# A change to a kernel

A Trainium2 kernel in raw Bass. Each change is traced through the code before it is run; then its result is given, and at the end why.

## The inputs

The reference program's inputs, by name, type and shape:

~~~text
x: float32 [3125, 64]
src: int32 [53125]
dst: int32 [53125]
edge_attr_16: float32 [53125, 16]
L0_gnn_W1: float32 [64, 64]
L0_gnn_b1: float32 [64]
L0_gnn_W2: float32 [64, 64]
L0_gnn_b2: float32 [64]
L0_gnn_gamma: float32 [64]
L0_gnn_beta: float32 [64]
L1_gnn_W1: float32 [64, 256]
L1_gnn_b1: float32 [256]
L1_gnn_W2: float32 [256, 256]
L1_gnn_b2: float32 [256]
L1_gnn_W3: float32 [256, 64]
L1_gnn_b3: float32 [64]
L2_gnn_enc_W: float32 [64, 64]
L2_gnn_enc_b: float32 [64]
L2_gnn_msg_W1: float32 [3, 144, 64]
L2_gnn_msg_b1: float32 [3, 64]
L2_gnn_msg_W2: float32 [3, 64, 64]
L2_gnn_msg_b2: float32 [3, 64]
L2_gnn_gru_Wih: float32 [3, 64, 192]
L2_gnn_gru_Whh: float32 [3, 64, 192]
L2_gnn_gru_bih: float32 [3, 192]
L2_gnn_gru_bhh: float32 [3, 192]
L2_gnn_ro_W1: float32 [64, 64]
L2_gnn_ro_b1: float32 [64]
L2_gnn_ro_W2: float32 [64, 64]
L2_gnn_ro_b2: float32 [64]
L3_gnn_W1: float32 [64, 64]
L3_gnn_a_src1: float32 [64]
L3_gnn_a_dst1: float32 [64]
L3_gnn_b1: float32 [64]
L3_gnn_W2: float32 [64, 64]
L3_gnn_a_src2: float32 [64]
L3_gnn_a_dst2: float32 [64]
L3_gnn_b2: float32 [64]
~~~

## The kernel

This version passes the check below. Parts that the changes do not touch are left out, as marked.

~~~python
from contextlib import ExitStack
import concourse.bass as bass
from concourse import mybir
F32 = mybir.dt.float32
I32 = mybir.dt.int32
I16 = mybir.dt.int16
BF16 = mybir.dt.bfloat16
ALU = mybir.AluOpType
ACT = mybir.ActivationFunctionType
AX = mybir.AxisListType
P = 128
N, E, D = 3125, 53125, 64
NT = -(-N // P)
NP = NT * P
COLS, GROUPS = 8, 4
SPAN = COLS * GROUPS
L = -(-E // P)
L = -(-L // SPAN) * SPAN
EP = P * L
NG = L // COLS
TRIPS = L // SPAN
RING, QRING, ERING = 8, 4, 4
W = D + 1
# ... lines 24 to 27 left out
CH = 512
NC = -(-NP // CH)
# ... lines 30 to 32 left out
NLAYER = 3
SKIP = 1 << 20
ZERO_W = L * D // NG
NQ = 6
NORM = [("std", "A"), ("norm", "V")]
PHASES = {
    "gin0": [("l0_carry", "V"), ("l0_T", "A"), ("l0_w1", "A"), ("l0_w2", "A"), ("l0_stats", "V")],
    "gin0_end": [("l0_bn", "A"), ("l0_back", "V")] + [("l0_" + n, w) for n, w in NORM],
    "gin1": [("l1_carry", "V"), ("l1_T", "A"), ("l1_w1a", "A"), ("l1_w1b", "A"), ("l1_w2a", "A"), ("l1_w2b", "A"),
# ... lines 42 to 44 left out
for _l in range(NLAYER):
    PHASES[f"gru{_l}"] = [(f"T{_l}", "A"), (f"agg{_l}", "A"), (f"rz{_l}", "A"),
                          (f"cell{_l}", "V"), (f"tanh{_l}", "A"), (f"state{_l}", "V")]
    PHASES[f"gru{_l}"] += ([(f"pq{_l + 1}", "V")] if _l < NLAYER - 1 else
# ... lines 49 to 55 left out
def wave(phase):
    names = [name for name, _ in PHASES[phase]]
    return [(names[k], step - k) for step in range(NC + len(names) - 1) for k in reversed(range(len(names)))
            if 0 <= step - k < NC]
ORDER = [item for phase in PHASES for item in wave(phase)]
# ... lines 61 to 91 left out
PASSES = ([Pass(0, HOT, lent=(1, 1, 1, 1)), Pass(1, HOT, fed=KEPT)]
          + [Pass(2 + l, HOT, fed=KEPT, lent=(2, 2, 1, 1)) for l in range(NLAYER)]
# ... lines 94 to 97 left out
BANKS_BEFORE = [sum(w.banks for w in PASSES[:k]) * TRIPS for k in range(len(PASSES) + 1)]
GATHERED = []
_seen = [0] * RING
for _k in range(len(PASSES)):
    for _g in range(NG):
        _s = (_k * NG + _g) % RING
# ... lines 104 to 113 left out
def slot_of(k, g):
    return (k * NG + g) % RING
def stores_before(k, g):
    return (k * NG + g) // RING
def tiles(c):
    return range(c * CH // P, min(NT, (c + 1) * CH // P))
# ... lines 120 to 123 left out
        self.eng, self.sem, self.n = eng, sem, 0
    def link(self, ins):
        ins.then_inc(self.sem, 1)
        self.n += 1
        self.eng.wait_ge(self.sem, self.n)
# ... lines 129 to 132 left out
def build(nc, a, out):
    with ExitStack() as ctx:
# ... lines 135 to 137 left out
        def sem(name):
            return ctx.enter_context(nc.semaphore(name))
# ... lines 140 to 142 left out
        qtab = [dram(f"qtab{l}", (NP, D)) for l in range(NLAYER)]
# ... lines 144 to 164 left out
        yN = nodes[:, 0:NT * W].rearrange("p (t d) -> p t d", t=NT)
# ... lines 166 to 178 left out
        q_row = sb("q_row", [P, NLAYER, D])
# ... lines 180 to 186 left out
        first = sb("first", [P, NT])
# ... lines 188 to 221 left out
        bn_chunk = sb("bn_chunk", [D, NC, 6])
# ... lines 223 to 233 left out
        w_pq = sb("w_pq", [P, NLAYER, 2 * D])
        w_e = sb("w_e", [P, NLAYER * D])
        w_e_parts = sb("w_e_parts", [P, 3, NLAYER * D], BF16)
        w_e_mix = sb("w_e_mix", [P, NLAYER * D], BF16)
        node_minus = sb("node_minus", [P, NT])
        b_pq = sb("b_pq", [P, NLAYER, 2 * D])
        w_m2 = sb("w_m2", [W, NLAYER, D])
        w_rz = sb("w_rz", [P, NLAYER, P])
        w_n = sb("w_n", [P, NLAYER, P])
        b_z, b_r = sb("b_z", [P, NLAYER, 2]), sb("b_r", [P, NLAYER, 2])
        b_n = sb("b_n", [P, NLAYER, 2])
# ... lines 245 to 279 left out
        dst_tail = ad_e[:].rearrange("p l o -> p (l o)")[:, 0:14].bitcast(I32)
        ps = ctx.enter_context(nc.psum_tensor("ps", [P, 8, 512], F32))
        src_in, edges_in, x_in, weights_in = sem("src_in"), sem("edges_in"), sem("x_in"), sem("weights_in")
        hot_src_in, hot_src_made, hot_src_out = sem("hot_src_in"), sem("hot_src_made"), sem("hot_src_out")
        consts_made = sem("consts_made")
        zero_made, zeros_out = sem("zero_made"), sem("zeros_out")
        rows_ready, rows_in, rows_used = sem("rows_ready"), sem("rows_in"), sem("rows_used")
        first_ready, first_out, first_in = sem("first_ready"), sem("first_out"), sem("first_in")
        prep_done = sem("prep_done")
        pens_ready, pens_turned = sem("pens_ready"), sem("pens_turned")
        lasts_ready, lasts_turned = sem("lasts_ready"), sem("lasts_turned")
        filled, done_a, done_v = sem("filled"), sem("done_a"), sem("done_v")
        vchain = sem("vchain")
        split_ready = sem("split_ready")
        src_hot_in = [sem(f"src_hot_in{s}") for s in range(2)]
        hot_ready, hot_used = sem("hot_ready"), sem("hot_used")
        hot_kept, hot_fed = ([sem(f"{name}{q}") for q in range(len(TILES))] for name in ("hot_kept", "hot_fed"))
        gap_made, lent_ready = sem("gap_made"), sem("lent_ready")
        ef_raw_in, ef_split, ef_mix_out = [sem(f"ef_raw_in{n}") for n in range(2)], sem("ef_split"), sem("ef_mix_out")
        w_e_split, w_e_in = sem("w_e_split"), sem("w_e_in")
        bank_done, evicted, parts_used = sem("bank_done"), sem("evicted"), sem("parts_used")
        gathered = [sem(f"gathered{s}") for s in range(RING)]
        slot_open = [sem(f"slot_open{s}") for s in range(RING)]
        q_in = [sem(f"q_in{s}") for s in range(QRING)]
        ef_in = [sem(f"ef_in{s}") for s in range(ERING)]
        hot_ef_in = sem("hot_ef_in")
        edge_product, edge_added = sem("edge_product"), sem("edge_added")
        edge_summed, clipped = sem("edge_summed"), sem("clipped")
        summed = sem("summed")
        gap_ready, weighted = sem("gap_ready"), sem("weighted")
        sums_in = [sem(f"sums_in{c}") for c in range(NC)]
        table_out, qtable_out = sem("table_out"), sem("qtable_out")
        q_scattered, q_row_in = sem("q_scattered"), sem("q_row_in")
        adtab_out, ad_scattered = sem("adtab_out"), sem("ad_scattered")
        ad_row_in, ad_in = sem("ad_row_in"), sem("ad_in")
        maxima_ready, maxima_turned = sem("maxima_ready"), sem("maxima_turned")
        carries_ready, carries_turned = sem("carries_ready"), sem("carries_turned")
# ... lines 317 to 323 stand in the diff
        def done(name, c):
            return (done_a if WHO[name] == "A" else done_v), DONE_AT[name, c]
        src_d, dst_d, x_d, ef_d = a["src"], a["dst"], a["x"], a["edge_attr_16"]
        FILL = lambda name, c: (filled, FILLED_AT[name, c])
        STATE = FM[1][D:P]
        pq = FM[6].rearrange("p (t d) -> p t d", t=NT)
        turned = FM[2][:, 0:3 * D]
        enc_wide = FM[2][:, 3 * D:3 * D + P]
        before_part = FM[7][:, 0:NT * W].rearrange("p (t d) -> p t d", d=W)
        def chunk_of(table, c):
            return table.rearrange("(t p) d -> p t d", p=P)[:, tiles(c).start:tiles(c).stop]
        def chunk(x, c, width=D):
            return x[:, tiles(c).start:tiles(c).stop, 0:width]
        def rows_of(k, g):
            return ringG[:, slot_of(k, g), 0:COLS * PASSES[k].width]
        def last_row_of(k):
            w = PASSES[k].width
            return rows_of(k, NG - 1)[:, (COLS - 1) * w:]
        def last_row_wide(k):
            return ringG[:, slot_of(k, NG - 1), (COLS - 1) * D:COLS * D + 1]
        ef_raw_d = ef_d.rearrange("f (h x) -> (f h) x", h=8)
        def ef_mix_d(k):
            return ef_mix[k * EF:(k + 1) * EF].rearrange("f (h x) -> (f h) x", h=8)
        sums_g = sums[0:EP].rearrange("(p l) d -> p (l d)", p=P)
        sums_wg = sums_w[0:EP].rearrange("(p l) d -> p (l d)", p=P)
        q_g = q_at_start.rearrange("(p l) d -> p (l d)", p=P)
        ad_g = ad_at_start.rearrange("(p l) d -> p (l d)", p=P)
        wih, whh = (a[f"L2_gnn_gru_W{n}"].rearrange("l k n -> k l n") for n in ("ih", "hh"))
        bih, bhh = (a[f"L2_gnn_gru_b{n}"].rearrange("l (g d) -> d l g", g=3) for n in ("ih", "hh"))
        weight_loads = [
            (w01[:], a["L0_gnn_W1"]), (w02[:], a["L0_gnn_W2"]),
            (c0[:, 0:1], a["L0_gnn_b1"].unsqueeze(1)), (c0[:, 1:2], a["L0_gnn_b2"].unsqueeze(1)),
            (c0[:, 2:3], a["L0_gnn_gamma"].unsqueeze(1)), (c0[:, 3:4], a["L0_gnn_beta"].unsqueeze(1)),
            (w11[:], a["L1_gnn_W1"]), (w12[:], a["L1_gnn_W2"].rearrange("(k p) n -> p k n", p=P)),
            (w13[:], a["L1_gnn_W3"].rearrange("(k p) n -> p k n", p=P)),
            (c1[:, 0:1], a["L1_gnn_b1"][0:P].unsqueeze(1)), (c1[:, 1:2], a["L1_gnn_b1"][P:HID].unsqueeze(1)),
# ... lines 360 to 374 left out
            (b_pq[:, :, D:2 * D], a["L2_gnn_msg_b1"].partition_broadcast(P)),
        ]
        for n in range(len(COMBOS)):
            weight_loads.append((w_e[n * EF:(n + 1) * EF].rearrange("k (l n) -> k l n", l=NLAYER),
# ... lines 379 to 392 left out
        def _(sp):
# ... lines 394 to 412 left out
            def load_edges(l, g):
                if g >= ERING:
                    sp.wait_ge(edge_product, l * NG + g - ERING + 1)
# ... lines 416 to 418 left out
            def load_hot_edges(l, i):
                k, way = 2 + l, PASSES[2 + l]
                if i:
                    sp.wait_ge(bank_done, BANKS_BEFORE[k] + i * way.banks)
                groups = ef_mix[:, i * SPAN * P:(i + 1) * SPAN * P].rearrange("r (j x) -> r j x", j=GROUPS)
                for h, js, n in way.places():
                    sp.dma_start(hot_features[:, n * P:(n + h * len(js)) * P].rearrange("r (j x) -> r j x", j=len(js)),
                                 groups[:, js[0]:js[-1] + 1, (COLS - h) * P:]).then_inc(hot_ef_in, 16)
            def load_starts(l, g):
                if g >= QRING:
                    sp.wait_ge(edge_summed, l * NG + g - QRING + 2)
                sp.dma_start(ringQ[:, g % QRING, :], q_g[:, g * COLS * D:(g + 1) * COLS * D]
                             ).then_inc(q_in[g % QRING], 16)
            def store_sums(k, g):
                w = PASSES[k].width
                sp.wait_ge(summed, k * NG + g + 1)
                sp.dma_start((sums_g if w == D else sums_wg)[:, g * COLS * w:(g + 1) * COLS * w], rows_of(k, g)
                             ).then_inc(slot_open[slot_of(k, g)], 16)
            def trip(k, i, l=None, after_first=None):
# ... lines 438 to 441 left out
                for j in range(GROUPS):
                    g = i * GROUPS + j
                    if l is not None:
                        if g + ERING < NG:
                            load_edges(l, g + ERING)
                        if g + QRING - 1 < NG and g:
                            load_starts(l, g + QRING - 1)
                    if k >= FIRST_FED and i + 2 < TRIPS:
                        feed_piece(k, i + 2, j)
                        if l is not None and j == GROUPS - 1:
# ... lines 452 to 455 left out
                    if after_first is not None and j == 0:
# ... lines 457 to 460 left out
            def feed_piece(k, i, q):
                way, m = PASSES[k], k * TRIPS + i
                if i == 0:
                    sp.wait_ge(bank_done, BANKS_BEFORE[k])
                elif q < len(TILES) - 1:
                    sp.wait_ge(hot_used, (len(TILES) - 1) * (m - 1) + q + 1)
                else:
                    sp.wait_ge(bank_done, BANKS_BEFORE[k] + i * way.banks)
# ... lines 469 to 495 left out
            sp.dma_start(first_d[0:NP].rearrange("(t p) o -> p (t o)", p=P), first[:]).then_inc(first_out, 16)
# ... lines 497 to 506 left out
            sp.wait_ge(w_e_split, 1)
            for k, (_, y) in enumerate(COMBOS):
                sp.dma_start(w_e_mix[k * EF:(k + 1) * EF], w_e_parts[k * EF:(k + 1) * EF, y]).then_inc(w_e_in, 16)
            next_sources(1)
            for c in range(NC):
# ... lines 512 to 525 left out
            for l in range(NLAYER):
# ... lines 527 to 529 left out
                for c in range(NC):
# ... lines 531 to 534 left out
                if l == 0:
                    sp.wait_ge(*FILL("enc", NC - 1))
# ... lines 537 to 545 left out
            for l in range(2):
                next_sources(5 + l)
                for c in range(NC):
# ... lines 549 to 558 left out
            for c in range(NC):
                sp.wait_ge(normed, c + 1)
                t = range(tiles(c).start, min(tiles(c).stop, full))
                if len(t):
                    sp.dma_start(out[t.start * P:t.stop * P].rearrange("(t p) d -> p t d", p=P),
                                 yN[:, t.start:t.stop, 0:D]).then_inc(out_done, 16)
            sp.dma_start(out[full * P:N], yN[0:N - full * P, full, 0:D]).then_inc(out_done, 16)
            sp.wait_ge(out_done, 16 * (-(-full * P // CH) + 1))
        @block.gpsimd
        def _(pool):
# ... lines 569 to 577 left out
            def gather_group(k, g):
                way, s, j = PASSES[k], slot_of(k, g), g % GROUPS
                table = x_d if k == 0 else tab[k][:, :]
                if stores_before(k, g):
                    pool.wait_ge(slot_open[s], 16 * stores_before(k, g))
                    pool.wait_ge(summed, k * NG + g - RING + 2)
# ... lines 584 to 587 left out
            def gather_pass(k):
                if k:
                    pool.wait_ge(table_out, 16 * NC * k)
                for g in range(NG):
                    gather_group(k, g)
            def gather_sums(k):
                for s in range(RING):
                    pool.wait_ge(slot_open[s], 16 * ((k + 1) * NG // RING + (s < (k + 1) * NG % RING)))
                source, width = (sums, D) if k < 5 else (sums_w, WG)
                for c in range(NC):
                    for t in tiles(c):
                        gather(gN[:, t, 0:width], source[:, :], end_i[:, t:t + 1]).then_inc(sums_in[c], 16)
# ... lines 600 to 609 left out
            pool.wait_ge(zeros_out, 16 * (NG + 3))
# ... lines 611 to 614 left out
            for l in range(NLAYER):
                for c in range(NC):
                    pool.wait_ge(*done(f"pq{l}", c))
                    for t in tiles(c):
                        scatter(q_at_start[:, :], start_i[:, t:t + 1], pq[:, t, D:]).then_inc(q_scattered, 16)
                pool.wait_ge(qtable_out, 16 * NC * (l + 1))
# ... lines 621 to 623 left out
            for l in range(2):
                if l:
                    pool.wait_ge(ad_in, 16 * l)
                for c in range(NC):
                    pool.wait_ge(*done(f"gh{l}", c))
                    for t in tiles(c):
                        scatter(ad_at_start[:, :], start_i[:, t:t + 1], adN[:, t, :]).then_inc(ad_scattered, 16)
                pool.wait_ge(adtab_out, 16 * NC * (l + 1))
# ... lines 632 to 635 left out
        def _(act):
            def evict(k, i, banks=None):
                way, m = PASSES[k], k * TRIPS + i
                banks = range(way.banks) if banks is None else banks
                if m and banks.start == 0:
                    act.wait_ge(parts_used, m)
                if i == 0 and 2 <= k < 5 and banks.start == 0:
                    act.wait_ge(q_scattered, 16 * NT * (k - 1))
                    act.wait_ge(qtable_out, 16 * NC * (k - 1))
                    act.wait_ge(table_out, 16 * NC * k)
                for b in banks:
                    n = min(2, way.u - 2 * b)
                    act.wait_ge(bank_done, BANKS_BEFORE[k] + i * way.banks + b + 1)
                    nc.scalar.copy(parts_of(way)[:, 2 * b:2 * b + n].rearrange("p u k d -> p u (k d)"),
                                   ps[:, b, :].rearrange("p (u x) -> p u x", u=2)[:, 0:n, 0:3 * way.width]
                                   ).then_inc(evicted, 1)
            gaps_made = [0]
            def make_lent(k, i, q):
# ... lines 654 to 656 left out
                if i == 0:
                    if q == 0 and k == 0:
                        act.wait_ge(split_ready, 1)
                    elif q == 0:
                        act.wait_ge(bank_done, BANKS_BEFORE[k])
                        act.wait_ge(*done(f"pq{k - 2}", NC - 1))
                elif q < len(TILES) - 1:
                    act.wait_ge(hot_used, (len(TILES) - 1) * (m - 1) + q + 1)
                else:
                    act.wait_ge(bank_done, BANKS_BEFORE[k] + i * way.banks)
# ... lines 667 to 676 left out
            def clip(l, g):
                act.wait_ge(edge_summed, l * NG + g + 1)
                nc.scalar.activation(rows_of(2 + l, g), rows_of(2 + l, g), ACT.Relu).then_inc(clipped, 1)
            def weigh(l, g):
                act.wait_ge(gap_ready, l * NG + g + 1)
                nc.scalar.activation(expo[:, g % 2], pair[:, g % 2], ACT.Exp).then_inc(weighted, 1)
                act.wait_ge(weighted, (l * NG + g) * (COLS + 2) + 1)
# ... lines 684 to 716 left out
            def run_wave(phase, work):
                for name, c in wave(phase):
                    if WHO[name] == "A":
                        if is_filled(name):
                            act.wait_ge(*FILL(name, c))
                        work[name](c, cols(c)).then_inc(done_a, 1)
            def bank(c, lo=0, hi=D):
                n = cols(c)
                return ps[lo:hi, c, 0:n.stop - n.start]
            def turn_to(array, rows=D):
                return lambda c, n: drain(array[0:rows, n], bank(c, 0, rows), ACT.Copy)
            def deviation(out_ap, squares):
                return nc.scalar.activation(out_ap, squares, ACT.Sqrt, bias=eps[:], scale=1.0 / D)
            def std(prev):
                def go(c, n):
                    act.wait_ge(*done(prev, c))
                    t = tiles(c)
                    return deviation(rstd[:, t.start:t.stop], stat[:, t.start:t.stop])
                return go
            def turned_banks(c, lo, hi):
                return ps[:, c, :].rearrange("p (t d) -> p t d", d=P)[:, 0:len(tiles(c)), lo:hi]
            def attention_table(c, n):
                nc.scalar.copy(chunk(gN, c, W), turned_banks(c, 0, W))
                nc.scalar.copy(chunk(adN, c, 2), turned_banks(c, W, WX))
                return nc.scalar.copy(chunk(yN, c), turned_banks(c, 1, W))
            act.sem_inc(evicted, OPEN)
# ... lines 743 to 757 left out
            act.wait_ge(prep_filled, 1)
            nc.scalar.copy(turned[:, 0:D], ps[:, 7, 0:D]).then_inc(prep_drained, 1)
            nc.scalar.copy(turned[0:D, D:3 * D], ps[0:D, 7, D:3 * D]).then_inc(prep_drained, 1)
            nc.scalar.activation(enc_wide[D:P], ident[D:P, :], ACT.Identity, bias=enc_b[D:P], scale=0.0
                                 ).then_inc(prep_drained, 1)
            act.wait_ge(prep_filled, 2)
            nc.scalar.copy(ew_pq[:], ps[0:D, 7, 3 * D:3 * D + P]).then_inc(prep_drained, 1)
# ... lines 765 to 767 left out
            run_wave("gin0", {
                "l0_T": turn_to(FM[0]),
                "l0_w1": lambda c, n: drain(FM[1][0:D, n], bank(c), ACT.Relu, c0[:, 0:1]),
                "l0_w2": lambda c, n: drain(FM[2][0:D, n], bank(c), ACT.Identity, c0[:, 1:2])})
# ... lines 772 to 774 left out
            run_wave("gin0_end", {
# ... lines 776 to 779 left out
            run_wave("gin1", {
                "l1_T": turn_to(FM[0]),
                "l1_w1a": lambda c, n: drain(FM[1][:, n], bank(c, 0, P), ACT.Relu, c1[:, 0:1]),
                "l1_w1b": lambda c, n: drain(FM[2][:, n], bank(c, 0, P), ACT.Relu, c1[:, 1:2]),
                "l1_w2a": lambda c, n: drain(FM[3][:, n], bank(c, 0, P), ACT.Relu, c1[:, 2:3]),
                "l1_w2b": lambda c, n: drain(FM[4][:, n], bank(c, 0, P), ACT.Relu, c1[:, 3:4]),
                "l1_std": std("l1_back"), "l2_T": turn_to(FM[0])})
            run_wave("enc", {"enc": lambda c, n: drain(STATE[:, n], bank(c, D, P), ACT.Identity, enc_b[D:P])})
            for l in range(NLAYER):
                act_pass(2 + l)
                def gates(c, n, l=l):
                    drain(FM[4][D:P, n], bank(c), ACT.Sigmoid, b_z[0:D, l, 0:1])
                    return drain(FM[3][D:P, n], bank(c, D, P), ACT.Sigmoid, b_r[D:P, l, 0:1])
# ... lines 793 to 795 left out
                run_wave(f"gru{l}", {
                    f"T{l}": turn_to(FM[0], W), f"agg{l}": lambda c, n: drain(FM[1][0:D, n], bank(c), ACT.Copy),
                    f"rz{l}": gates, f"tanh{l}": new_value,
                    "ro1": lambda c, n: drain(FM[2][0:W, n], bank(c, 0, W), ACT.Relu, c_ro[:, 0:1]),
                    "l2_std": std("l2_back"), "gT0": turn_to(FM[0]), "gh0": attention_table})
            for l in range(2):
# ... lines 802 to 804 left out
                def node_weights(c, n, l=l):
                    act.wait_ge(*done(f"gtop{l}", c))
                    t = tiles(c)
                    drain(gap3[:, t.start:t.stop], gap3[:, t.start:t.stop], ACT.Exp).then_inc(node_weighted, 1)
                    act.wait_ge(node_weighted, l * NC + c + 1)
# ... lines 810 to 813 left out
                run_wave(f"gat{l}", {
                    f"gexp{l}": node_weights,
                    "gT1": lambda c, n: drain(FM[0][0:D, n], bank(c), ACT.Relu, g_b0[:]), "gh1": attention_table})
# ... lines 817 to 819 left out
        def _(v):
# ... lines 821 to 826 left out
            def banked(c, width=D):
                return ps[:, c, :].rearrange("p (t d) -> p t d", d=P)[:, 0:len(tiles(c)), 0:width]
            def run_wave(phase, work):
                for name, c in wave(phase):
                    if WHO[name] == "V":
                        work[name](c).then_inc(done_v, 1)
                        v.wait_ge(*done(name, c))
# ... lines 834 to 842 left out
            def start_piece(k, i, q):
# ... lines 844 to 848 left out
                if i == 0:
                    if q == 0 and k:
                        v.wait_ge(bank_done, BANKS_BEFORE[k])
                    if q == 0 and k == 2:
                        v.wait_ge(*FILL("enc", NC - 1))
                elif q < len(TILES) - 1:
                    v.wait_ge(hot_used, (len(TILES) - 1) * (m - 1) + q + 1)
                else:
                    v.wait_ge(bank_done, BANKS_BEFORE[k] + i * way.banks)
# ... lines 858 to 870 left out
            def take_products(k, i):
                way, m, first_g = PASSES[k], k * TRIPS + i, i * GROUPS
                part, w, s0 = parts_of(way), way.width, slot_of(k, first_g)
                v.wait_ge(evicted, OPEN + BANKS_BEFORE[k] + (i + 1) * way.banks)
# ... lines 875 to 892 left out
            def pooled_trip(k, i, beside=None):
                take_products(k, i)
                ahead = i + 2 if i + 2 < TRIPS else None
                for j in range(GROUPS):
# ... lines 897 to 899 left out
                    v.wait_ge(gathered[s], 16 * GATHERED[k * NG + g])
                    for u in range(COLS):
                        if u == 0:
                            if g:
                                v.wait_ge(summed, k * NG + g)
# ... lines 905 to 909 left out
                        else:
                            ins.then_inc(summed, 1)
                        if ahead is not None:
# ... lines 913 to 916 left out
                    if beside is not None:
                        beside(j)
            def message_trip(l, i):
# ... lines 920 to 922 left out
                for j in range(GROUPS):
# ... lines 924 to 926 left out
                    after = ringQ[:, (g + 1) % QRING, :] if g + 1 < NG else None
                    v.wait_ge(gathered[s], 16 * GATHERED[k * NG + g])
                    v.wait_ge(edge_product, l * NG + g + 1)
                    n = PASSES[k].cold(j) * D
                    v.tensor_tensor(rows[:, 0:n], rows[:, 0:n], ps[:, EBANK + g % 2, 0:n], ALU.add).then_inc(edge_added, 1)
                    if after is not None:
                        v.wait_ge(q_in[(g + 1) % QRING], 16 * (l * (NG // QRING) + (g + 1) // QRING + 1))
                    if ahead is not None:
                        start_piece(k, ahead, j)
                    v.wait_ge(edge_added, l * NG + g + 1)
                    v.tensor_tensor(rows, rows, q, ALU.add).then_inc(edge_summed, 1)
                    row_done = q_done = None
                    for x in range(COLS + AHEAD):
                        if x < COLS and after is not None:
# ... lines 941 to 943 left out
                        if x < AHEAD:
                            if ahead is not None:
# ... lines 946 to 948 left out
                        if u == 0:
                            v.wait_ge(clipped, l * NG + g + 1)
# ... lines 951 to 955 left out
                        else:
                            ins.then_inc(summed, 1)
                        if ahead is not None:
                            make_tile(k, ahead, j, x)
                    v.wait_ge(summed, k * NG + g + 1)
                    if after is not None:
                        v.wait_ge(vchain, q_done)
            def attend_trip(l, i):
# ... lines 964 to 966 left out
                for j in range(GROUPS):
# ... lines 968 to 972 left out
                    v.wait_ge(gathered[s], 16 * GATHERED[k * NG + g])
# ... lines 974 to 980 left out
                    if ahead is not None:
# ... lines 982 to 985 left out
                    for u in range(COLS):
                        v.wait_ge(weighted, (l * NG + g) * (COLS + 2) + u + 3)
                        if u:
                            v.wait_ge(vchain, row_done)
                        elif g:
                            v.wait_ge(summed, k * NG + g)
# ... lines 992 to 996 left out
                        else:
                            ins.then_inc(summed, 1)
                        if ahead is not None and u % 2 == 0:
# ... lines 1000 to 1005 left out
            def spread(c):
                t, y, sq = tiles(c), chunk(yN, c), chunk(gN, c)
                link(v.tensor_tensor(sq, y, y, ALU.mult))
                return v.tensor_reduce(stat[:, t.start:t.stop], sq, AX.X, ALU.add)
            def norm(prefix, dst):
                def go(c):
                    t = tiles(c)
# ... lines 1013 to 1015 left out
                    return v.tensor_tensor(chunk(dst, c), chunk(yN, c), wide(r), ALU.mult)
                return go
            def back(name):
                def go(c):
                    v.wait_ge(*FILL(name, c))
                    link(v.tensor_tensor(chunk(yN, c), chunk(xN, c), banked(c), ALU.add))
                    return spread(c)
                return go
            def node_sums(name, k, extra):
                def go(c):
                    v.wait_ge(sums_in[c], 16 * len(tiles(c)) * (k + 1))
                    v.wait_ge(*FILL(name, c))
                    link(v.tensor_tensor(chunk(yN, c), chunk(gN, c), banked(c), ALU.add))
                    return extra(c)
                return go
            def add_x(c):
                return v.tensor_tensor(chunk(yN, c), chunk(yN, c), chunk(xN, c), ALU.add)
            def message_table(l):
                def go(c):
                    v.wait_ge(*FILL(f"pq{l}", c))
                    return v.tensor_tensor(chunk(pq, c, P), banked(c, P), b_pq[:, l, :].unsqueeze(1).to_broadcast(
                        [P, len(tiles(c)), P]), ALU.add)
# ... lines 1038 to 1041 left out
            link(v.memset(b_pq[:, :, 0:D], 0.0))
# ... lines 1043 to 1097 left out
            v.scalar_tensor_tensor(first[:], edge_row[:], float(L), count[:], ALU.mult, ALU.add
                                   ).then_inc(first_ready, 1)
            v.wait_ge(pens_turned, 1)
            link(v.tensor_copy(pen_row[:, 0:P], ps[0:1, 7, 0:P]))
            v.tensor_scalar(last_row[:], pen_row[:, 1:P + 1], -1.0, None, ALU.is_lt).then_inc(lasts_ready, 1)
            v.wait_ge(lasts_turned, 1)
            link(v.tensor_copy(last_of[:], ps[:, 7, 0:1]))
            v.wait_ge(weights_in, 16 * len(weight_loads))
            link(v.tensor_scalar(centre[:], ident[0:D, 0:D], -1.0 / D, None, ALU.add))
            link(v.tensor_copy(gwx[:, :, 1:W], gw[:]))
            mean_out(w13[:])
            mean_out(b13[:])
            mean_out(ro2[:].unsqueeze(1))
            mean_out(gwx[:, 1:2, 1:W])
            mean_out(g_b1[:].unsqueeze(1))
            link(v.tensor_tensor(b_z[0:D, :, 0], b_z[0:D, :, 0], b_z[0:D, :, 1], ALU.add))
            link(v.tensor_tensor(b_r[D:P, :, 0], b_r[D:P, :, 0], b_r[D:P, :, 1], ALU.add))
            link(v.tensor_copy(w_e_parts[:, 0], w_e[:]))
            link(v.tensor_tensor(w_e[:], w_e[:], w_e_parts[:, 0], ALU.subtract))
            link(v.tensor_copy(w_e_parts[:, 1], w_e[:]))
            v.tensor_tensor(w_e_parts[:, 2], w_e[:], w_e_parts[:, 1], ALU.subtract).then_inc(w_e_split, 1)
            pooled_trip(0, 10)
            v.wait_ge(first_in, 48)
            link(v.tensor_tensor(has[:], nxt[:], first[:], ALU.is_gt))
            link(v.tensor_tensor(deg[:], nxt[:], first[:], ALU.subtract))
            link(v.tensor_scalar(no_edge[:], has[:], BIG, -BIG, ALU.mult, ALU.add))
            link(v.tensor_scalar(tmp[:], nxt[:], -1.0 - EP, None, ALU.add))
            link(v.tensor_tensor(tmp[:], tmp[:], has[:], ALU.mult))
            link(v.tensor_scalar(tmp[:], tmp[:], float(EP), None, ALU.add))
            link(v.tensor_copy(end_i[:], tmp[:]))
            link(v.tensor_scalar(tmp[:], has[:], float(-SKIP), float(SKIP), ALU.mult, ALU.add))
            link(v.tensor_tensor(tmp[:], tmp[:], first[:], ALU.add))
            link(v.tensor_copy(start_i[:], tmp[:]))
            pooled_trip(0, 11)
            link(v.tensor_scalar(FM[1], FM[1], tail[:, 0:1], None, ALU.is_le))
            v.scalar_tensor_tensor(spans[:], FM[6], tail[:, 1:2], FM[1], ALU.is_gt, ALU.mult).then_inc(prep_done, 1)
            pooled_trip(0, 12)
            def chunk_stats(c):
                mean_out(chunk(xN, c))
# ... lines 1137 to 1143 stand in the diff
            v.wait_ge(bn_done, 1)
            link(v.reciprocal(bn[:, 4:5], bn[:, 3:4]))
            link(v.tensor_tensor(bn[:, 5:6], bn[:, 4:5], c0[:, 2:3], ALU.mult))
            link(v.tensor_tensor(bn[:, 6:7], bn[:, 0:1], bn[:, 5:6], ALU.mult))
            v.tensor_tensor(bn[:, 7:8], c0[:, 3:4], bn[:, 6:7], ALU.subtract).then_inc(bn_scale_ready, 1)
            run_wave("gin0_end", {"l0_back": back("l0_back"), "l0_norm": norm("l0", xN)})
            split_table(1, xN[:])
            make_unit(1, 0)
            make_unit(1, 1)
            for i in range(TRIPS):
                pooled_trip(1, i)
                if i < 8:
                    raw = ef_raw[i % 2]
                    v.wait_ge(ef_raw_in[i % 2], 16 * (i // 2 + 1))
                    if i:
                        v.wait_ge(ef_mix_out, 16 * len(COMBOS) * i)
                    link(v.tensor_copy(ef_parts[:, 0], raw))
                    link(v.tensor_tensor(raw, raw, ef_parts[:, 0], ALU.subtract))
                    link(v.tensor_copy(ef_parts[:, 1], raw))
                    v.tensor_tensor(ef_parts[:, 2], raw, ef_parts[:, 1], ALU.subtract).then_inc(ef_split, 1)
            v.wait_ge(table_out, 16 * NC)
            run_wave("gin1", {"l1_carry": node_sums("l1_carry", 1, add_x), "l1_back": back("l1_back"),
                              "l1_norm": norm("l1", xN), "pq0": message_table(0)})
            for l in range(NLAYER):
                split_table(2 + l, pq[:, :, 0:D])
                make_unit(2 + l, 0)
                v.wait_ge(q_row_in, 16 * (l + 1))
                v.wait_ge(q_in[0], 16 * (l * (NG // QRING) + 1))
                for u in range(COLS):
                    link(running(2 + l, 0, u, ringQ[:, 0, :], q_row[:, l, :]))
                make_unit(2 + l, 1)
                for i in range(TRIPS):
                    message_trip(l, i)
                if l == NLAYER - 1:
                    link(v.memset(gN[:, :, W:WG], 1.0))
                v.tensor_copy(gN[:, :, D], deg[:]).then_inc(deg_ready, 1)
# ... lines 1180 to 1194 left out
                run_wave(f"gru{l}", {f"cell{l}": cell, f"state{l}": state, f"pq{l + 1}": message_table(l + 1),
                                     "l2_back": back("l2_back"), "l2_norm": norm("l2", xN)})
            for l in range(2):
                k = 5 + l
                v.wait_ge(*done(f"gh{l}", NC - 1))
# ... lines 1200 to 1223 left out
                link(v.tensor_scalar(tails[:, 0:W], last_row_of(k)[:, 1:WG], tail_max[:, 1:2], None, ALU.mult))
                link(v.tensor_tensor(tails[:, W:W + 1], tail_max[:, 0:1], last_of[:], ALU.mult))
                v.tensor_copy(tails[:, W + 1:W + 2], last_of[:]).then_inc(tails_ready, 1)
                v.wait_ge(carried, l + 1)
                spanned = ps[:].rearrange("p c n -> p (c n)").rearrange("p (t d) -> p t d", d=P)[:, 0:NT]
                link(v.tensor_scalar(beside_it, spanned[:, :, W + 1], BIG, -BIG, ALU.mult, ALU.add))
                link(v.tensor_tensor(beside_it, beside_it, spanned[:, :, W], ALU.add))
                link(v.tensor_tensor(top_beside[:], beside_it, itself, ALU.max))
                def node_maxima(c, k=k, own=own):
                    v.wait_ge(sums_in[c], 16 * len(tiles(c)) * (k + 1))
                    t = slice(tiles(c).start, tiles(c).stop)
                    link(v.tensor_tensor(own[:, t], no_edge[:, t], gN[:, t, 0], ALU.add))
                    link(v.tensor_tensor(top[:, t], own[:, t], top_beside[:, t], ALU.max))
                    return v.tensor_tensor(gap3[:, t], three[:, t], wide(top[:, t], 3), ALU.subtract)
                def attend(c, l=l):
                    v.wait_ge(*done(f"gexp{l}", c))
                    t = slice(tiles(c).start, tiles(c).stop)
                    y, rows = chunk(yN, c), gN[:, t, 1:WG]
                    link(v.tensor_tensor(rows, rows, wide(gap3[:, t, 0], W), ALU.mult))
                    link(v.tensor_tensor(rows, rows, before_part[:, t], ALU.add))
                    link(v.tensor_tensor(y, y, wide(gap3[:, t, 2]), ALU.mult))
                    link(v.tensor_tensor(y, y, gN[:, t, 1:W], ALU.add))
                    link(v.scalar_tensor_tensor(tmp[:, t], gN[:, t, W], 1e-16, gap3[:, t, 2], ALU.add, ALU.add))
                    link(v.reciprocal(tmp[:, t], tmp[:, t]))
                    if l == 0:
                        link(v.memset(gN[:, t, W:WG], 1.0))
                        return v.tensor_tensor(y, y, wide(tmp[:, t]), ALU.mult)
                    link(v.tensor_tensor(y, y, wide(tmp[:, t]), ALU.mult))
                    link(add_x(c))
                    return spread(c)
                run_wave(f"gat{l}", {f"gtop{l}": node_maxima, f"gmix{l}": attend})
            v.sem_inc(spread_ready, 1)
            v.wait_ge(spread_done, 1)
            link(v.reciprocal(rstd[:], rstd[:]))
            for c in range(NC):
                t = tiles(c)
                v.tensor_tensor(chunk(yN, c), chunk(yN, c), wide(rstd[:, t.start:t.stop]), ALU.mult).then_inc(normed, 1)
# ... lines 1261 to 1274 stand in the diff
                        mm = pe.matmul(ps[:, c, j * P:j * P + width], spans[:, t * P:(t + 1) * P], tails,
                                       start=True, stop=True)
                    return mm
                return go
            def turn(source, width=D):
                def go(c):
                    for j, t in enumerate(tiles(c)):
                        mm = pe.transpose(ps[0:width, c, j * P:(j + 1) * P], source[:, t, 0:width], ident[:])
                    return mm
                return go
            def gathered_turned(l):
                def go(c):
                    n = cols(c)
                    pe.wait_ge(sums_in[c], 16 * len(tiles(c)) * (3 + l))
                    pe.matmul(ps[0:W, c, 0:n.stop - n.start], last_row_wide(2 + l), spans[:, n], start=True, stop=False)
                    for j, t in enumerate(tiles(c)):
                        mm = pe.matmul(ps[0:W, c, j * P:(j + 1) * P], gN[:, t, 0:W], ident[:], start=False,
                                       stop=(t == tiles(c).stop - 1))
                    return mm
                return go
            def last_layer(c):
                m = len(tiles(c))
                pe.matmul(ps[:, c, :].rearrange("p (t d) -> p t d", d=P)[:, 0:m, 0:D], ones_row[:], b13[:, 0:m, :],
                          start=True, stop=False)
                for j, t in enumerate(tiles(c)):
                    for x in range(2):
                        mm = pe.matmul(ps[:, c, j * P:j * P + D], FM[3 + x][:, t * P:(t + 1) * P], w13[:, x, :],
                                       start=False, stop=(x == 1 and j == m - 1))
                return mm
            def product(pairs, rows=D):
                def go(c):
                    n = cols(c)
                    for q, (wt, x) in enumerate(pairs):
                        mm = pe.matmul(ps[0:rows, c, 0:n.stop - n.start], wt, x[:, n], start=(q == 0),
                                       stop=(q == len(pairs) - 1))
                    return mm
                return go
            def node_product(x, wt, width):
                def go(c):
                    for j, t in enumerate(tiles(c)):
# ... lines 1315 to 1318 left out
            def fetch_piece(k, at, q, first):
# ... lines 1320 to 1331 left out
                for some in banks:
# ... lines 1333 to 1336 left out
                    for t in TILES[q]:
                        for u in range(2 * some.start, min(way.u, 2 * some.stop)):
# ... lines 1339 to 1341 left out
                            if opens and not first:
                                pe.wait_ge(evicted, at(way.banks, OPEN + BANKS_BEFORE[k] - way.banks + b + 1))
# ... lines 1344 to 1353 left out
            def fetch_unit(k, at, first=False):
                for q in range(len(TILES)):
                    fetch_piece(k, at, q, first)
            def edge_products(l, s, bank, loaded, added, j):
                pe.wait_ge(ef_in[s], loaded)
                if added is not None:
                    pe.wait_ge(edge_added, added)
                for u in range(PASSES[2 + l].cold(j)):
                    mm = pe.matmul(ps[:, EBANK + bank, u * D:(u + 1) * D], ringE[:, s, u * P:(u + 1) * P],
                                   w_e_mix[:, l * D:(l + 1) * D], start=True, stop=True)
                mm.then_inc(edge_product, 1)
            def message_pass(l):
                k, loads = 2 + l, l * (NG // ERING)
                def single(g):
                    edge_products(l, g % ERING, g % 2, 16 * (loads + g // ERING + 1), l * NG + g - 1 if g >= 2 else None,
# ... lines 1369 to 1372 left out
                with pe.Fori(1, TRIPS) as i:
                    for q in range(len(TILES)):
                        fetch_piece(k, trip_of(i), q, False)
                        edge_products(l, (q + 2) % ERING, q % 2, i * 16 + 16 * (loads + (q + 2) // ERING),
                                      i * GROUPS + (l * NG + q + 1 - GROUPS), (q + 2) % GROUPS)
                for g in range(NG - 2, NG):
                    single(g)
            pe.wait_ge(split_ready, 1)
            fetch_unit(0, trip_of(0), True)
            with pe.Fori(1, COUNT_FROM + 1) as i:
                fetch_unit(0, trip_of(i))
            pe.wait_ge(rows_ready, 1)
            def row_product(t):
                if t >= 2:
                    pe.wait_ge(rows_used, t - 1)
                pe.matmul(ps[:, 6 + t % 2, 0:L + 1], spans[:, t * P:(t + 1) * P], dst_f[:], start=True, stop=True
                          ).then_inc(rows_in, 1)
            for n in range(COUNT_TRIPS):
                for q in range(len(TILES)):
                    fetch_piece(0, trip_of(COUNT_FROM + 1 + n), q, False)
                    row_product(n * GROUPS + q)
            for t in range(COUNT_TRIPS * GROUPS, NT):
                row_product(t)
            pe.wait_ge(rows_used, NT)
            pe.wait_ge(pens_ready, 1)
            pe.transpose(ps[0:1, 7, 0:P], flag[:, 4:5], ident[:]).then_inc(pens_turned, 1)
            pe.wait_ge(lasts_ready, 1)
            pe.transpose(ps[:, 7, 0:1], last_row[:], ones[0:1, :]).then_inc(lasts_turned, 1)
            with pe.Fori(11, TRIPS) as i:
                fetch_unit(0, trip_of(i))
            pe.wait_ge(weights_in, 16 * len(weight_loads))
            pe.transpose(ps[:, 7, 0:D], enc_w[:], ident[0:D, 0:D])
            for l in range(2):
                mm = pe.transpose(ps[0:D, 7, (1 + l) * D:(2 + l) * D], gw[:, l, :], ident[0:D, 0:D])
            mm.then_inc(prep_filled, 1)
            pe.wait_ge(prep_drained, 3)
            at = 3 * D
            pe.matmul(ps[0:D, 7, at:at + P], turned[D:P, 0:D], w_pq[D:P, 0, :], start=True, stop=True)
            for l in range(2):
                pe.matmul(ps[0:D, 6, 4 * l:4 * l + 3], turned[0:D, (1 + l) * D:(2 + l) * D], g_a[:, l, :],
# ... lines 1413 to 1428 stand in the diff
                "l1_w2b": product([(w12[:, 0, P:HID], FM[1]), (w12[:, 1, P:HID], FM[2])], P),
                "l1_back": last_layer, "l2_T": turn(xN), "pq0": node_product(FM[0][0:D], ew_pq[:], 2 * D)})
            for c in range(NC):
                pe.wait_ge(*done("pq0", c))
            run_wave("enc", {"enc": product([(enc_w[:], FM[0][0:D])], P)})
            pe.wait_ge(*done("enc", NC - 1))
            for l in range(NLAYER):
                pe.wait_ge(split_ready, 3 + l)
# ... lines 1437 to 1443 stand in the diff
                        "ro1": product([(ro1[D:P], STATE)], W), "l2_back": node_product(FM[2][0:W], ro2[:], D),
                        "gT0": turn(xN), "gh0": node_product(FM[0][0:D], gwx[:, 0, :], WX)}
                if l < NLAYER - 1:
                    work[f"pq{l + 1}"] = node_product(STATE, w_pq[D:P, l + 1, :], 2 * D)
                run_wave(f"gru{l}", work)
            for l in range(2):
                k = 5 + l
                pe.wait_ge(split_ready, k + 1)
                fetch_unit(k, trip_of(0), True)
                with pe.Fori(1, TRIPS) as i:
                    fetch_unit(k, trip_of(i))
                pe.wait_ge(maxima_ready, l + 1)
                pe.transpose(ps[0:1, 7, 0:P], running_max[:, L:L + 1], ident[:]).then_inc(maxima_turned, 1)
                pe.wait_ge(carries_ready, l + 1)
                pe.transpose(ps[:, 7, 0:1], car_row[:, 1, :], ones[0:1, :]).then_inc(carries_turned, 1)
                pe.wait_ge(tails_ready, l + 1)
                for c in range(NC):
                    mm = carries(tails[:], W + 2)(c)
                mm.then_inc(carried, 1)
                run_wave(f"gat{l}", {"gT1": turn(yN), "gh1": node_product(FM[0][0:D], gwx[:, 1, :], WX)})
_LAID_OUT = ("x", "src", "dst", "edge_attr_16")
def kernel(**inputs):
    import numpy as np
    import concourse.bacc as bacc
    from concourse.bass_utils import run_bass_kernel_spmd as run
    nc = bacc.Bacc("TRN2", target_bir_lowering=False, num_devices=1)
    arrays = {k: np.ascontiguousarray(v) for k, v in inputs.items() if k not in _LAID_OUT}
    x, src, dst, ef = (np.asarray(inputs[k]) for k in _LAID_OUT)
    arrays["x"] = np.concatenate([x, np.zeros((NP - N, D), x.dtype)])
    arrays["src"] = np.concatenate([src, np.zeros(EP - E, src.dtype)]).reshape(P, L)
    arrays["dst"] = np.concatenate([dst, np.full(EP - E, N, dst.dtype)]).reshape(P, L)
    arrays["none"] = np.full((1, 1), -1, dst.dtype)
    by_trip = arrays["src"].T.reshape(TRIPS, SPAN, P)
    for n, hot in enumerate(HOT_SETS):
        order = next(way for way in PASSES if way.hot == hot).columns()
        arrays[f"hot_src{n}"] = np.ascontiguousarray(by_trip[:, order]).reshape(P, -1)
    padded = np.concatenate([ef, np.zeros((EP - E, EF), ef.dtype)]).reshape(P, L, EF)
# ... lines 1481 to 1487 left out
~~~

## The check

Each version is built for the chip and then run in the instruction-level simulator with its race detector on. The run must end, and the outputs must be finite and agree with the reference within bounds. A version can fail by a data race, a semaphore race, a deadlock, NaN or inf, wrong values, a read of memory that it has not written, or a refusal by the build. The simulator fills memory that was never written with NaN and refuses most reads of bytes that still belong to an earlier tile.

## Change 1, to the kernel above

~~~diff
--- before.py
+++ after.py
@@ -317,7 +317,7 @@
         tail_gap, tail_scale, tails_ready = sem("tail_gap"), sem("tail_scale"), sem("tails_ready")
         bn_scale_ready, bn_done = sem("bn_scale_ready"), sem("bn_done")
         spread_ready, spread_done = sem("spread_ready"), sem("spread_done")
-        prep_filled, prep_drained = sem("prep_filled"), sem("prep_drained")
+        prep_filled, prep_drained, prep_read = sem("prep_filled"), sem("prep_drained"), sem("prep_read")
         deg_ready, carried, node_weighted, normed = sem("deg_ready"), sem("carried"), sem("node_weighted"), sem("normed")
         out_done = sem("out_done")
         OPEN = 8
@@ -1137,7 +1137,9 @@
                 v.wait_ge(*done("l0_w2", c))
                 return v.bn_stats(bn_chunk[:, c, :], FM[2][0:D, c * CH:min(N, (c + 1) * CH)])
             v.wait_ge(prep_drained, 4)
-            link(v.tensor_tensor(b_pq[:, 0, :], b_pq[:, 0, :], ps[:, 7, 3 * D + P:3 * D + 2 * P], ALU.add))
+            v.tensor_tensor(b_pq[:, 0, :], b_pq[:, 0, :], ps[:, 7, 3 * D + P:3 * D + 2 * P], ALU.add
+                            ).then_inc(prep_read, 1)
+            v.wait_ge(prep_read, 1)
             run_wave("gin0", {"l0_carry": node_sums("l0_carry", 0, add_x), "l0_stats": chunk_stats})
             link(v.bn_aggr(bn[:, 0:2], bn_chunk[:].rearrange("p c s -> p (c s)")))
             v.sem_inc(bn_scale_ready, 1)
@@ -1261,14 +1263,31 @@
         @block.tensor
         def _(pe):
             pe.wait_ge(consts_made, 7)
-            def run_wave(phase, work):
+            def run_wave(phase, work, idle=None):
                 names = [name for name, _ in PHASES[phase]]
                 for name, c in wave(phase):
                     if is_filled(name):
                         k = names.index(name)
+                        if idle and k == 1:
+                            idle(c)
                         if k:
                             pe.wait_ge(*done(names[k - 1], c))
                         work[name](c).then_inc(filled, 1)
+            def idle_products(bank, number):
+                for _x in range(number):
+                    pe.matmul(ps[:, bank, 0:NLAYER * D], w_e_parts[:, 0, 0:P], w_e_parts[:, 0, :], start=True, stop=True)
+            def to_wave(k, groups):
+                pe.wait_ge(evicted, OPEN + BANKS_BEFORE[k + 1])
+                for g in range(NG - groups, NG):
+                    pe.wait_ge(summed, k * NG + g + 1)
+                    if g < NG - 1:
+                        idle_products(5, 45)
+            def to_sums(k, c, bank, first=0, each=12, last=None):
+                idle_products(bank, first)
+                n = len(tiles(c))
+                for j in range(n - 1) if last is None else range(n - 1 - last, n - 1):
+                    pe.wait_ge(sums_in[c], 16 * (n * k + j + 1))
+                    idle_products(bank, each)
             def carries(tails, width=D):
                 def go(c):
                     for j, t in enumerate(tiles(c)):
@@ -1413,16 +1432,23 @@
                           start=True, stop=True)
             pe.matmul(ps[:, 7, at + P:at + 2 * P], enc_wide[D:P, :], w_pq[D:P, 0, :], start=True, stop=True
                       ).then_inc(prep_filled, 1)
-            pe.wait_ge(summed, NG)
-            run_wave("gin0", {"l0_carry": carries(last_row_of(0)), "l0_T": turn(yN),
+            pe.wait_ge(w_e_split, 1)
+            pe.wait_ge(prep_read, 1)
+            to_wave(0, 4)
+            def idle_gin0(c):
+                to_sums(0, c, 7, 50 if c == 0 else 0, 14, None if c == 0 else 1)
+            def idle_gin1(c):
+                if c == 0:
+                    to_sums(1, 0, 7, 50)
+            run_wave("gin0", idle=idle_gin0, work={"l0_carry": carries(last_row_of(0)), "l0_T": turn(yN),
                               "l0_w1": product([(w01[:], FM[0][0:D])]), "l0_w2": product([(w02[:], FM[1][0:D])])})
             run_wave("gin0_end", {"l0_back": node_product(FM[1][0:D], centre[:], D)})
             pe.wait_ge(split_ready, 2)
             fetch_unit(1, trip_of(0), True)
             with pe.Fori(1, TRIPS) as i:
                 fetch_unit(1, trip_of(i))
-            pe.wait_ge(summed, 2 * NG)
-            run_wave("gin1", {
+            to_wave(1, 8)
+            run_wave("gin1", idle=idle_gin1, work={
                 "l1_carry": carries(last_row_of(1)), "l1_T": turn(yN),
                 "l1_w1a": product([(w11[:, 0:P], FM[0][0:D])], P), "l1_w1b": product([(w11[:, P:HID], FM[0][0:D])], P),
                 "l1_w2a": product([(w12[:, 0, 0:P], FM[1]), (w12[:, 1, 0:P], FM[2])], P),
@@ -1437,7 +1463,8 @@
                 if l == 0:
                     pe.wait_ge(w_e_in, 16 * len(COMBOS))
                 message_pass(l)
-                pe.wait_ge(summed, (3 + l) * NG)
+                to_wave(2 + l, 4)
+                to_sums(2 + l, 0, 5, 70)
                 pe.wait_ge(deg_ready, l + 1)
                 work = {f"T{l}": gathered_turned(l), f"agg{l}": product([(w_m2[:, l, :], FM[0][0:W])]),
                         f"rz{l}": product([(w_rz[:, l, :], FM[1])], P), f"cell{l}": product([(w_n[:, l, :], FM[1])], P),
~~~

### Trace

1. The diff in order.
 - A semaphore `prep_read` is added.
 - The Vector add into `b_pq[:, 0, :]` from PSUM bank 7 now increments `prep_read` instead of the chain semaphore, with a wait after it.
 - The tensor block's `run_wave` gains `idle`. New helpers are `idle_products` (matmuls into `ps[:, bank, 0:192]`), `to_wave` (waits `evicted`, `summed`; bank 5) and `to_sums` (waits `sums_in[c]`).
 - Before gin0 there are waits on `w_e_split` and `prep_read`, then `to_wave(0, 4)`. gin0 and gin1 get idle hooks on bank 7.
 - gin1 gets `to_wave(1, 8)`; each message pass gets `to_wave(2 + l, 4)` and `to_sums(2 + l, 0, 5, 70)`.

2. Constants. N = 3125 gives NT = 25 and NP = 3200. L = 416, NG = 52, TRIPS = 13, NC = 7. `tiles(c)` has 4 tiles for c = 0..5 and 1 tile (24) for c = 6.

3. Are the idle operands legal and written? `w_e_parts` is `[P, 3, 192]` BF16. The stationary operand is `[128, 128]` and the moving one `[128, 192]`. The output is 192 fp32 = 768 bytes, inside one 2 KiB bank, with `start=True, stop=True`. `w_e_parts[:, 0]` is written by `link(v.tensor_copy(w_e_parts[:, 0], w_e[:]))`, and the chain of links ends in `.then_inc(w_e_split, 1)`. `pe.wait_ge(w_e_split, 1)` precedes every idle product. `edge_products` contracts all 128 rows of `w_e_mix`, filled from the same parts, so all rows carry weights. The read is ordered.

4. Bank 7 before gin0. ACT drains bank 7 with four increments of `prep_drained`. Vector waits for 4, reads `ps[:, 7, 3 * D + P:...]`, and increments `prep_read` on completion; TensorE waits for it before any idle product. Rows were finished by `rows_used, NT`. The gin0 wave uses banks c = 0..6 only, so bank 7 has no other user then. Can `prep_read` hang? Vector reaches it after `pooled_trip(0, 12)`, whose PE work was issued earlier, and ACT's fourth drain needs only `prep_filled` 2, already issued. No cycle forms. The following `v.wait_ge(prep_read, 1)` replaces the wait that `link` gave.

5. Bank 5 in `to_wave(k, ...)`. `pe.wait_ge(evicted, OPEN + BANKS_BEFORE[k + 1])` covers every eviction through pass k, and each ACT copy increments on completion, so no ACT read of bank 5 is left. For k = 0 the waits are `summed` 49..52, with 45 products after the first three; for k = 1 they are 97..104. In message passes Vector still reads `ps[:, EBANK + g % 2, ...]` for groups 50 and 51 while bank 5 is being written. Would `EBANK` be 5? Its definition is left out. The count loop uses `6 + t % 2` beside pass 0's fetches, which fits 6 and 7 but does not prove it. No printed line makes this a collision.

6. Later overwrite of bank 5: the wave's product for c = 5 comes on the same PE queue with `start=True`; matmuls complete in program order by the Trainium skill's TensorE page. Idle sums are never read.

7. The hooks by hand. In gin0, `l0_T` has k == 1, so `idle(c)` runs before `pe.wait_ge(*done("l0_carry", c))`. For c = 0: 50 products, then j = 0, 1, 2 wait `sums_in[0]` at 16, 32, 48. For c = 1..5: `range(2, 3)` waits 48. For c = 6: `range(-1, 0)` gives j = -1 and a wait for 16 * (0 - 1 + 1) = 0, always true; what a builder does with a wait for zero is not shown. gin1, c = 0: 80, 96, 112. Message layer l = 0: 144, 160, 176; l = 2: 208, 224, 240. Pool posts all these without anything from the waiting wave, so there is no deadlock: the transposes or `node_sums` needed the full counts anyway.

8. Which increments meet those waits? Pool issues `gather(gN[:, t, 0:width], source[:, :], end_i[:, t:t + 1]).then_inc(sums_in[c], 16)` for four t in a row, with no wait between them. All four share `sums_in[c]`. Before the change every wait was at `16 * len(tiles(c)) * (k + 1)`, i.e. 64 for k = 0, which needs all four. The new waits at 16, 32, 48 lie inside the group. Can value 16 be met by something other than tile 0's gather? The DMA page of the Trainium skill says two DMAs in flight that share a semaphore can fill the count for each other, since the engines finish independently and nothing orders DMAs across them; issue on one queue is no completion order. So 16 may come from tile 1's increments or a mixture.

9. Does data depend on it? After such a wait TensorE only runs idle products, which touch no gathered byte; the real consumers keep the full waits (`node_sums`, and `gathered_turned` at `16 * len(tiles(c)) * (3 + l)`). Numbers are therefore safe. The check, however, also fails a semaphore race as such: a wait that different increments can meet. That matches these waits literally, on every schedule, beginning with c = 0 of gin0.

10. Does the kernel elsewhere wait partway through an in-flight group? Printed DMA waits are full or per slot: `weights_in` at `16 * len(weight_loads)`, `first_in` at 48, `q_scattered` at `16 * NT * (k - 1)`, `table_out` at `16 * NC * k`; rings use one semaphore per slot (`gathered[s]`, `q_in[s]`, `ef_in[s]`, `slot_open[s]`). No printed precedent shows a partial wait being accepted.

11. Weighing. Values, memory and progress hold; bank 5 against `EBANK` rests on an unseen line. The certain oddity is the partial waits on `sums_in[c]`, met first in gin0 chunk 0 at 16 while four gathers are outstanding. The forecast is a semaphore-race report there, with a residual chance that the detector orders gathers of one Pool queue and accepts the waits.

Verdict before the run: it fails with a semaphore race (chance of passing: 33 in 100).

### Result

The version failed with a semaphore race.

~~~text
SemaphoreRace: PE (I-33193) waits for semaphore $181 sums_in0 >= 16, which can be met by Pool (I-3709) (incremented it to 16) and also by Pool (I-3718) (incremented it to 64): on hardware the wait may pass after either.
~~~

## Trying a fix

Steps 8 and 9 found it: PE's `sums_in0 >= 16` is `to_sums`'s wait at j = 0, k = 0, and Pool's I-3709 and I-3718 are unordered gathers sharing that semaphore. One semaphore per tile, with full waits over all tiles, keeps arrival pacing without serializing Pool.

~~~diff
--- before.py
+++ after.py
@@ -308,5 +308,5 @@
         summed = sem("summed")
         gap_ready, weighted = sem("gap_ready"), sem("weighted")
-        sums_in = [sem(f"sums_in{c}") for c in range(NC)]
+        sums_in = [sem(f"sums_in{t}") for t in range(NT)]
         table_out, qtable_out = sem("table_out"), sem("qtable_out")
         q_scattered, q_row_in = sem("q_scattered"), sem("q_row_in")
@@ -597,5 +597,5 @@
                 for c in range(NC):
                     for t in tiles(c):
-                        gather(gN[:, t, 0:width], source[:, :], end_i[:, t:t + 1]).then_inc(sums_in[c], 16)
+                        gather(gN[:, t, 0:width], source[:, :], end_i[:, t:t + 1]).then_inc(sums_in[t], 16)
             made(pool.memset(ident[:], 0.0), 1)
             made(pool.affine_select(out=ident[:], in_=ident[:], compare_op=ALU.not_equal, fill=1.0, base=0,
@@ -1024,5 +1024,6 @@
             def node_sums(name, k, extra):
                 def go(c):
-                    v.wait_ge(sums_in[c], 16 * len(tiles(c)) * (k + 1))
+                    for t in tiles(c):
+                        v.wait_ge(sums_in[t], 16 * (k + 1))
                     v.wait_ge(*FILL(name, c))
                     link(v.tensor_tensor(chunk(yN, c), chunk(gN, c), banked(c), ALU.add))
@@ -1233,5 +1234,6 @@
                 link(v.tensor_tensor(top_beside[:], beside_it, itself, ALU.max))
                 def node_maxima(c, k=k, own=own):
-                    v.wait_ge(sums_in[c], 16 * len(tiles(c)) * (k + 1))
+                    for t in tiles(c):
+                        v.wait_ge(sums_in[t], 16 * (k + 1))
                     t = slice(tiles(c).start, tiles(c).stop)
                     link(v.tensor_tensor(own[:, t], no_edge[:, t], gN[:, t, 0], ALU.add))
@@ -1286,6 +1288,6 @@
                 idle_products(bank, first)
                 n = len(tiles(c))
-                for j in range(n - 1) if last is None else range(n - 1 - last, n - 1):
-                    pe.wait_ge(sums_in[c], 16 * (n * k + j + 1))
+                for j in range(n - 1) if last is None else range(max(0, n - 1 - last), n - 1):
+                    pe.wait_ge(sums_in[tiles(c)[j]], 16 * (k + 1))
                     idle_products(bank, each)
             def carries(tails, width=D):
@@ -1305,5 +1307,6 @@
                 def go(c):
                     n = cols(c)
-                    pe.wait_ge(sums_in[c], 16 * len(tiles(c)) * (3 + l))
+                    for t in tiles(c):
+                        pe.wait_ge(sums_in[t], 16 * (3 + l))
                     pe.matmul(ps[0:W, c, 0:n.stop - n.start], last_row_wide(2 + l), spans[:, n], start=True, stop=False)
                     for j, t in enumerate(tiles(c)):
~~~

Each semaphore then gets 16 from one gather per pass, and the next pass's gather comes after the consumers' full waits, so no second increment can meet a wait. Chunk 6 loses its wait for zero and the 14 products after it. The risks are 18 more semaphores, likely within the 256 on the core, of which some are reserved, a left-out reader of `sums_in` using the old counts, and a hidden collision on bank 5. These are smaller than the fault cured. Chance of passing: 82 in 100.

The patched version passed the check.

The run confirms the race is gone and, in the simulator (the patched version was not run on a chip), that no left-out reader needs the old counts. It cures the fault: each tile's gather has its own semaphore, Pool issues gathers without waits as before, and the pacing stays. It gives up chunk 6's 14 idle products in gin0 and spends 18 more semaphores. That the next pass's gathers come after this pass's waits, TensorE's pacing waits included, rests partly on left-out lines, where Pool calls `gather_sums`; the pass bears it out for the simulator.

## Why change 1 failed

An increment that a wait does not count is safe when it is ordered after the wait, or after the increments that the wait counts. The four gathers of a chunk had neither order. Before the change, `16 * len(tiles(c)) * (k + 1)` counted every gather of the chunk through that pass, so no gather of that pass was left over on its semaphore to race. On a chip the waits would only have mistimed idle matmuls that read `w_e_parts`; the consumers of the rows kept full counts.

The trace in hindsight. Step 8 decided it, and step 9 correctly kept the data safe while applying the checker's rule.

Step 7 is false at "l = 2: 208, 224, 240": `to_sums(2 + l, 0, 5, 70)` gives k = 4 there, so the waits are 272, 288, 304; the quoted values belong to l = 1.

Step 5 rested on the left-out `EBANK`. The patched version keeps bank 5 in `to_wave` and in the message layers' `to_sums`, so its pass closes that doubt for the simulator. Step 11's residual chance, that gathers of one Pool queue count as ordered, is refuted by the message.

The build did not refuse step 7's zero wait for c = 6, since the failing version got as far as a race report; the patched version no longer makes that wait. Step 4 is loose where it has ACT drain bank 7 with four increments: the third increment of `prep_drained` comes from the activation that reads `ident`, and only the other three read bank 7, which leaves its conclusion standing.

To carry over. When a change adds a wait on a semaphore that several instructions increment, check that the value counts every increment that is ordered neither after the wait nor after the increments it counts: a value that leaves such an increment out, and can be met by it instead of one that it counts, is a semaphore race even if the wait only paces work and guards no data. Where DMAs in flight together are to pace work one by one, a semaphore for each of them gives every wait a count of its own.
